# A change to a kernel

A Trainium2 kernel in Tile. Each change is traced through the code before it is run; then its result is given, and at the end why.

## The inputs

From the reference program:

~~~python
kernel_name = 'mk_prb_d1_jaxref_r4_e43d69'
_drawn_inputs = setup_inputs
def setup_inputs(seed: int=0):
    np.random.seed(seed)
    _w = jnp.asarray
    def _L0_attn_setup():
        import jax, jax.numpy as jnp
        import numpy as np
        import math
        D_MODEL = 256
        NUM_HEADS = 16
        D_HEAD = D_MODEL // NUM_HEADS
        N_FREQ = D_HEAD // 2 + 1
        COMPRESSION_RATIO = 0.5
        def _spectral_filter(t, mask):
            tf = jnp.fft.rfft(t, axis=-1)
            tf = tf * mask
            return jnp.fft.irfft(tf, n=t.shape[-1], axis=-1).astype(t.dtype)
        key = jax.random.key(seed)
        k_x, k_qkv, k_out, k_b, k_m = jax.random.split(key, 5)
        B, S = (2, 512)
        x = jax.random.normal(k_x, (B, S, D_MODEL), dtype=jnp.float32)
        w_qkv = jax.random.normal(k_qkv, (D_MODEL, 3 * D_MODEL), dtype=jnp.float32) / math.sqrt(D_MODEL)
        w_out = jax.random.normal(k_out, (D_MODEL, D_MODEL), dtype=jnp.float32) / math.sqrt(D_MODEL)
        b_out = jax.random.normal(k_b, (D_MODEL,), dtype=jnp.float32) * 0.01
        init_logit = math.log(COMPRESSION_RATIO / (1.0 - COMPRESSION_RATIO))
        mask_logits = init_logit + 0.1 * jax.random.normal(k_m, (N_FREQ,), dtype=jnp.float32)
        return {'x': x, 'w_qkv': w_qkv, 'w_out': w_out, 'b_out': b_out, 'mask_logits': mask_logits}
    _L0_attn_in = _L0_attn_setup()
    def _L0_ffn_setup():
        import jax, jax.numpy as jnp
        import numpy as np
        import math
        BETA = 0.9
        THRESHOLD = 1.0
        NUM_STEPS = 5
        ALPHA = 2.0
        @jax.custom_vjp
        def spike_fn(u):
            return (u > 0).astype(u.dtype)
        def _spike_fwd(u):
            return (spike_fn(u), u)
        def _spike_bwd(u, g):
            s = jnp.pi / 2.0 * ALPHA * u
            return (g * (ALPHA / 2.0) / (1.0 + s * s),)
        spike_fn.defvjp(_spike_fwd, _spike_bwd)
        key = jax.random.key(seed)
        k1, k2, k3 = jax.random.split(key, 3)
        n_embd = 256
        x = jax.random.normal(k1, (4, 512, n_embd), dtype=jnp.float32)
        W_fc = jax.random.normal(k2, (4 * n_embd, n_embd), dtype=jnp.float32) / math.sqrt(n_embd)
        W_proj = jax.random.normal(k3, (n_embd, 4 * n_embd), dtype=jnp.float32) / math.sqrt(4 * n_embd)
        return {'x': x, 'W_fc': W_fc, 'W_proj': W_proj}
    _L0_ffn_in = _L0_ffn_setup()
    _d = {'L0_attn_x': _L0_attn_in['x'], 'L0_attn_w_qkv': _L0_attn_in['w_qkv'], 'L0_attn_w_out': _L0_attn_in['w_out'], 'L0_attn_b_out': _L0_attn_in['b_out'], 'L0_attn_mask_logits': _L0_attn_in['mask_logits'], 'L0_ffn_W_fc': _L0_ffn_in['W_fc'], 'L0_ffn_W_proj': _L0_ffn_in['W_proj']}
    _x0 = _d['L0_attn_x']
    _d['L0_attn_x'] = jax.random.normal(jax.random.fold_in(jax.random.key(seed), 1), (2, 2048, 256), dtype=_x0.dtype)
    del _x0
    return _d
def setup_inputs(seed=0):
    import zlib
    import numpy as np
    out = dict(_drawn_inputs(seed))
    spreads = {}
    factors = {'L0_attn_b_out': 7.009, 'L0_attn_mask_logits': 35.705}
    for name, (base, spread) in spreads.items():
        noise = np.random.default_rng([zlib.crc32(name.encode()), seed]).standard_normal(out[name].shape)
        drawn = base * np.exp(spread * noise) if base else spread * noise
        out[name] = jnp.asarray(drawn.astype(out[name].dtype))
    for name, factor in factors.items():
        out[name] = (out[name] * factor).astype(out[name].dtype)
    return out
~~~

## The kernel

This version passes the check below.

~~~python
from contextlib import ExitStack
import concourse.bass as bass
import concourse.tile as tile
from concourse import mybir
from concourse.bass import ds
from concourse.masks import make_identity
from concourse._compat import with_exitstack
F32 = mybir.dt.float32
F32R = mybir.dt.float32r
BF16 = mybir.dt.bfloat16
I32 = mybir.dt.int32
AF = mybir.ActivationFunctionType
ALU = mybir.AluOpType
AX = mybir.AxisListType
PSUM = bass.MemoryType.PSUM
DRAM = bass.MemoryType.DRAM
P = 128
B, S, D = 2, 2048, 256
H, DH = 16, 16
FF = 4 * D
NBLK = B * S // 512
NFP = FF // 256
VW = H * 17 + 15
EPS = 1e-5
MSLACK = 0.505
MLIMIT_BITS = 0x42000000
@with_exitstack
def tile_spectral_attention_spiking_ffn(
    ctx: ExitStack,
    tc: tile.TileContext,
    x: bass.AP,
    wqk_t: bass.AP,
    wv: bass.AP,
    w_out: bass.AP,
    b_out: bass.AP,
    logits: bass.AP,
    wfc_t: bass.AP,
    wpr_t: bass.AP,
    dft: bass.AP,
    pick: bass.AP,
    blk: bass.AP,
    out: bass.AP,
):
    nc = tc.nc
    V, A, G, T, SP = nc.vector, nc.scalar, nc.gpsimd, nc.tensor, nc.sync
    ORDERED = {T.engine, A.engine, V.engine}
    def f(t):
        return t.bitcast(F32)
    const = ctx.enter_context(tc.tile_pool(name="const", bufs=1))
    dram = ctx.enter_context(tc.tile_pool(name="dram", bufs=1, space=DRAM))
    ps2 = ctx.enter_context(tc.tile_pool(name="ps2", bufs=3, space=PSUM))
    ps1 = ctx.enter_context(tc.tile_pool(name="ps1", bufs=1, space=PSUM))
    def psum2():
        return ps2.tile([P, 2, 512], F32, tag="ps2", name="ps2")
    def psum1(tag):
        return ps1.tile([P, 512], F32, tag=tag, name=tag)
    qkh = [dram.tile([4 * P, S], F32, tag=f"qkh{b}", name=f"qkh{b}") for b in range(B)]
    qkl = [dram.tile([4 * P, S], F32, tag=f"qkl{b}", name=f"qkl{b}") for b in range(B)]
    mhl = [dram.tile([H, 2, S], F32, tag=f"mhl{b}", name=f"mhl{b}") for b in range(B)]
    xtd = dram.tile([D, B * S], F32, tag="xtd", name="xtd")
    resd = dram.tile([B * S, D], F32, tag="resd", name="resd")
    atd = [[dram.tile([H, DH + 1, 1024], F32, tag=f"atd{b}{h}", name=f"atd{b}{h}") for h in range(2)]
           for b in range(B)]
    ident = const.tile([P, P], F32, tag="ident", name="ident")
    make_identity(nc, ident)
    vaug = [const.tile([P, S // P, VW], F32, tag=f"vaug{b}", name=f"vaug{b}") for b in range(B)]
    bias_o = const.tile([P, D], F32, tag="bias_o", name="bias_o")
    wo_h = const.tile([P, 2, D], F32R, tag="wo_h", name="wo_h")
    wo_l = const.tile([P, 2, D], F32R, tag="wo_l", name="wo_l")
    wfc_h = const.tile([P, 2, FF], F32R, tag="wfc_h", name="wfc_h")
    wfc_l = const.tile([P, 2, FF], F32R, tag="wfc_l", name="wfc_l")
    wpr_h = const.tile([P, 8, D], F32R, tag="wpr_h", name="wpr_h")
    wpr_l = const.tile([P, 8, D], F32R, tag="wpr_l", name="wpr_l")
    y0 = [const.tile([P, 512], F32, tag=f"y0{i}", name=f"y0{i}") for i in range(2)]
    qst = [const.tile([P, 1024], F32R, tag=f"qst{i}", name=f"qst{i}") for i in range(2)]
    kst = [const.tile([P, S], F32R, tag=f"kst{i}", name=f"kst{i}") for i in range(2)]
    wa = tc.alloc_tile_pool(name="wa", bufs=1)
    wk = tc.alloc_tile_pool(name="wk", bufs=2)
    def load_x(n):
        t = wk.tile([P, 4, D], F32, tag="x", name="x", bufs=3)
        SP.dma_start(t[:], x[n * 512:(n + 1) * 512, :].rearrange("(t p) d -> p t d", p=P))
        return t
    ordered = tc.manual_schedule(engines=ORDERED)
    ordered.__enter__()
    xs = {0: load_x(0)}
    lg = wa.tile([9, 1], F32, tag="lg", name="lg")
    A.dma_start(lg[:], logits[:])
    pk = wa.tile([9, P], F32, tag="pk", name="pk")
    A.dma_start(pk[:], pick[:])
    gd = wa.tile([P, P], F32, tag="gd", name="gd")
    A.dma_start(gd[:], dft[:])
    wraw = wk.tile([P, 4, D], F32, tag="h0", name="wraw")
    SP.dma_start(wraw[:], wqk_t.rearrange("(m p) d -> p m d", p=P))
    bkf = wa.tile([P, 32], F32, tag="bkf", name="bkf")
    A.dma_start(bkf[:], blk[:])
    A.activation(lg[:], lg[:], AF.Exp, scale=-1.0)
    V.tensor_scalar(lg[:], lg[:], 1.0, None, ALU.add)
    V.reciprocal(lg[:], lg[:])
    pm = psum1("acc")
    T.matmul(pm[:, 0:1], pk[:], lg[:], start=True, stop=True)
    mg = wa.tile([P, P], F32, tag="mg", name="mg")
    mk = wa.tile([P, 1], F32, tag="mk", name="mk")
    V.tensor_copy(mk[:], pm[:, 0:1])
    V.tensor_scalar(mg[:], gd[:], mk[:], None, ALU.mult)
    pm = psum1("misc")
    T.matmul(pm[:, :P], gd[:], mg[:], start=True, stop=True)
    cf = wa.tile([P, P], F32, tag="cf", name="cf")
    V.tensor_copy(cf[:], pm[:, :P])
    bk = wa.tile([P, 32], BF16, tag="bk", name="bk")
    V.tensor_copy(bk[:], bkf[:])
    wqk_h = wa.tile([P, 2, 512], F32R, tag="wqk_h", name="wqk_h")
    wqk_l = wa.tile([P, 2, 512], F32R, tag="wqk_l", name="wqk_l")
    pw = psum2()
    for c in range(2):
        for m in range(4):
            T.matmul(pw[:, c, m * P:(m + 1) * P], wraw[:, m, c * P:(c + 1) * P], cf[:],
                     start=(m == 0), stop=(m == 3), skip_group_check=True)
    A.copy(wqk_h[:], pw[:])
    V.tensor_tensor(wqk_l[:], pw[:], f(wqk_h[:]), ALU.subtract)
    def load_split(src, hi, lo):
        raw = wk.tile([P, 4, D], F32, tag="h0", name="wraw").rearrange("p a b -> p (a b)")
        raw = raw[:, :src.shape[1] * src.shape[2]].rearrange("p (a b) -> p a b", a=src.shape[1])
        SP.dma_start(raw, src)
        A.copy(hi, raw)
        G.tensor_tensor(lo, raw, f(hi), ALU.subtract)
    wv_h = wa.tile([P, 2, D], F32R, tag="wv_h", name="wv_h")
    wv_l = wa.tile([P, 2, D], F32R, tag="wv_l", name="wv_l")
    def layernorm(n):
        xt = xs.pop(n)
        st = wk.tile([P, 4, 6], F32, tag="st", name="st")
        mv = wk.tile([P, 4, 2], F32, tag="mv", name="mv")
        for t in range(4):
            V.bn_stats(st[:, t, :], xt[:, t, :])
            V.bn_aggr(mv[:, t, :], st[:, t, :])
        sm = wk.tile([P, 4, 4], F32, tag="sm", name="sm")
        var, rt, t1, nm = sm[:, 0, :], sm[:, 1, :], sm[:, 2, :], sm[:, 3, :]
        V.tensor_scalar(var, mv[:, :, 1], EPS, None, ALU.add)
        A.activation(rt, var, AF.Sqrt)
        V.tensor_scalar(nm, mv[:, :, 0], -1.0, None, ALU.mult)
        V.reciprocal(rt, rt)
        V.tensor_tensor(t1, rt, rt, ALU.mult)
        V.tensor_tensor(t1, t1, var, ALU.mult)
        V.tensor_scalar(t1, t1, -0.5, 1.5, ALU.mult, ALU.add)
        V.tensor_tensor(rt, rt, t1, ALU.mult)
        for t in range(4):
            (V if n == 0 else G).tensor_scalar(xt[:, t, :], xt[:, t, :], nm[:, t:t + 1], rt[:, t:t + 1],
                            ALU.add, ALU.mult)
        return xt
    def transpose_x(n, xt):
        pt = psum2()
        for c in range(2):
            for t in range(4):
                T.transpose(pt[:, c, t * P:(t + 1) * P], xt[:, t, c * P:(c + 1) * P], ident[:])
        xh = wk.tile([P, 2, 512], F32R, tag="xh", name="xh")
        xl = wk.tile([P, 2, 512], F32R, tag="xl", name="xl")
        A.copy(xh[:], pt[:])
        V.tensor_tensor(xl[:], pt[:], f(xh[:]), ALU.subtract)
        if n < NBLK - 1:
            xf = wk.tile([P, 2, 512], F32, tag="xf", name="xf", bufs=1)
            G.tensor_tensor(xf[:], f(xh[:]), f(xl[:]), ALU.add)
            SP.dma_start(xtd[:, n * 512:(n + 1) * 512].rearrange("(c p) t -> p c t", p=P), xf[:])
        return xh, xl
    nq = {}
    fm = wa.tile([64, B], F32, tag="fm", name="fm")
    def qk(n, xh, xl):
        b, blkn = n // 4, n % 4
        sq = wk.tile([P, 4, 512], BF16, tag="sq", name="sq", bufs=1)
        for o in range(2):
            pq = psum2()
            for i in range(2):
                m = 2 * o + i
                k = 0
                for c in range(2):
                    for w, r in ((wqk_h, xh), (wqk_l, xh), (wqk_h, xl)):
                        T.matmul(pq[:, i, :], w[:, c, m * P:(m + 1) * P], r[:, c, :],
                                 start=(k == 0), stop=(k == 5))
                        k += 1
            hi = wk.tile([P, 2, 512], F32R, tag="qh", name="qh", bufs=3)
            lo = wk.tile([P, 2, 512], F32R, tag="ql", name="ql", bufs=3)
            A.copy(hi[:], pq[:])
            A.activation(sq[:, 2 * o:2 * o + 2, :], pq[:], AF.Square)
            V.tensor_tensor(lo[:], pq[:], f(hi[:]), ALU.subtract)
            for dst, src in ((qkh[b], hi), (qkl[b], lo)):
                SP.dma_start(
                    dst[o * 256:(o + 1) * 256, blkn * 512:(blkn + 1) * 512].rearrange(
                        "(m p) t -> p m t", p=P), f(src[:]))
        return sq
    def norms(n, sq):
        b, blkn = n // 4, n % 4
        if blkn == 0:
            nq[b] = (wa.tile([64, 4, 512], F32, tag="nq", name="nq"),
                     wa.tile([P, 4], F32, tag=f"nm{b}", name="nm"))
        pn = psum1("acc")
        for m in range(4):
            T.matmul(pn[m * 32:(m + 1) * 32, :], bk[:], sq[:, m, :], start=True, stop=True)
        V.tensor_copy(nq[b][0][:, blkn, :], pn[0:64, :])
        V.tensor_reduce(nq[b][1][:, blkn:blkn + 1], pn[:], AX.X, ALU.max)
    def offsets(b):
        nqb, nmb = nq[b]
        top = wk.tile([P, 2], F32, tag="top", name="top")
        V.tensor_reduce(top[:, 0:1], nmb[:], AX.X, ALU.max)
        pk1 = psum1("acc")
        T.matmul(pk1[0:64, 0:1], ident[:, 64:128], top[:, 0:1], start=True, stop=True)
        V.tensor_copy(top[0:64, 1:2], pk1[0:64, 0:1])
        V.tensor_scalar(fm[:, b:b + 1], top[0:64, 0:1], top[0:64, 1:2], MSLACK, ALU.add, ALU.mult)
        m = nqb.rearrange("p a b -> p (a b)")
        for j in range(2):
            part = m[:, j * 1024:(j + 1) * 1024]
            G.tensor_scalar(part, part, top[0:64, 1:2], MSLACK, ALU.add, ALU.mult)
            hi = wk.tile([P, 2, 512], F32R, tag="qh", name="mh", bufs=3).rearrange("p a b -> p (a b)")
            lo = wk.tile([P, 2, 512], F32R, tag="ql", name="ml", bufs=3).rearrange("p a b -> p (a b)")
            G.tensor_scalar(hi[0:64], part, 1.0, 0.0, ALU.mult, ALU.add)
            G.tensor_tensor(lo[0:64], part, f(hi[0:64]), ALU.subtract)
            for o in range(2):
                for c, src in enumerate((hi, lo)):
                    SP.dma_start(mhl[b][o * 8:(o + 1) * 8, c, j * 1024:(j + 1) * 1024],
                                 f(src[o * 32:o * 32 + 8, :]))
    def vproj(n, xh, xl):
        b, blkn = n // 4, n % 4
        pv = psum2()
        for t in range(4):
            k = 0
            for c in range(2):
                for w, r in ((wv_h, xh), (wv_l, xh), (wv_h, xl)):
                    T.matmul(pv[:, t // 2, (t % 2) * D:(t % 2 + 1) * D],
                             r[:, c, t * P:(t + 1) * P], w[:, c, :],
                             start=(k == 0 and t % 2 == 0), stop=(k == 5 and t % 2 == 1),
                             skip_group_check=True)
                    k += 1
        va = vaug[b][:, blkn * 4:(blkn + 1) * 4, :H * 17].rearrange(
            "p t (h d) -> p t h d", d=17)[:, :, :, :DH]
        A.copy(va, pv.rearrange("p a (t h d) -> p (a t) h d", t=2, d=DH))
    def fc(xh, xl, fp):
        ph = psum2()
        for i in range(2):
            k = 0
            fo = (2 * fp + i) * P
            for c in range(2):
                for w, r in ((wfc_h, xh), (wfc_l, xh), (wfc_h, xl)):
                    T.matmul(ph[:, i, :], w[:, c, fo:fo + P], r[:, c, :],
                             start=(k == 0), stop=(k == 5))
                    k += 1
        h = wk.tile([P, 2, 512], F32, tag="h0", name="h")
        hh = wk.tile([P, 2, 512], F32R, tag="qh", name="hh", bufs=3)
        hl = wk.tile([P, 2, 512], F32R, tag="ql", name="hl", bufs=3)
        A.activation(h[:], ph[:], AF.Relu)
        V.tensor_tensor(h[:], h[:], h[:], ALU.mult)
        A.copy(hh[:], h[:])
        V.tensor_tensor(hl[:], h[:], f(hh[:]), ALU.subtract)
        return hh, hl
    def proj(yb, fp, hh, hl):
        for t in range(4):
            for i in range(2):
                fo = 2 * fp + i
                for k, (h, w) in enumerate(((hh, wpr_h), (hh, wpr_l), (hl, wpr_h))):
                    T.matmul(yb[t // 2][:, (t % 2) * D:(t % 2 + 1) * D],
                             h[:, i, t * P:(t + 1) * P], w[:, fo, :],
                             start=(fo == 0 and k == 0 and t % 2 == 0),
                             stop=(fo == 7 and k == 2 and t % 2 == 1),
                             skip_group_check=True)
    groups = [(b, hf, pr) for b in range(B) for hf in range(2) for pr in range(H // 2)]
    def load_offsets(gi):
        b, hf, pr = groups[gi]
        for i in range(2):
            SP.dma_start(f(qst[gi % 2][i * 64 + 48:i * 64 + 50, :]),
                         mhl[b][2 * pr + i, :, hf * 1024:(hf + 1) * 1024])
    def load_stacks(gi):
        b, hf, pr = groups[gi]
        q, k = f(qst[gi % 2][:]), f(kst[gi % 2][:])
        for i in range(2):
            r = (2 * pr + i) * DH
            for j, (qs, ks) in enumerate(((qkh[b], qkh[b]), (qkl[b], qkh[b]), (qkh[b], qkl[b]))):
                o = i * 64 + j * DH
                SP.dma_start(q[o:o + DH, :], qs[r:r + DH, hf * 1024:(hf + 1) * 1024])
                SP.dma_start(k[o:o + DH, :], ks[256 + r:256 + r + DH, :])
    xs[1] = load_x(1)
    xn = {0: layernorm(0)}
    load_split(wv.rearrange("(c p) n -> p c n", p=P), wv_h[:], wv_l[:])
    xs[2] = load_x(2)
    xn[1] = layernorm(1)
    for b in range(B):
        G.memset(vaug[b][:, :, H * 17:], 1.0)
        G.memset(vaug[b][:, :, :H * 17].rearrange("p t (h d) -> p t h d", d=17)[:, :, :, DH], 1.0)
    xt = transpose_x(0, xn.pop(0))
    vproj(0, *xt)
    for n in range(NBLK):
        xh, xl = xt
        if n + 2 < NBLK:
            xn[n + 2] = layernorm(n + 2)
        if n + 3 < NBLK:
            xs[n + 3] = load_x(n + 3)
        if n == NBLK - 2:
            A.preload_act_table(AF.Exp)
        sq = qk(n, xh, xl)
        if n + 1 < NBLK:
            xt = transpose_x(n + 1, xn.pop(n + 1))
        if n > 0:
            vproj(n, xh, xl)
        norms(n, sq)
        if n == 0:
            for i in range(2):
                G.memset(f(qst[i][:]), 0.0)
                G.memset(f(kst[i][:]), -1.0)
        if n in (1, 2):
            c = n - 1
            load_split(wfc_t[c * P:(c + 1) * P, :].rearrange("p (c f) -> p c f", c=1),
                       wfc_h[:, c:c + 1, :], wfc_l[:, c:c + 1, :])
        if n in (3, 4):
            c = n - 3
            load_split(wpr_t[c * 512:(c + 1) * 512, :].rearrange("(f p) d -> p f d", p=P),
                       wpr_h[:, 4 * c:4 * c + 4, :], wpr_l[:, 4 * c:4 * c + 4, :])
        if n == 5:
            load_split(w_out.rearrange("(c p) n -> p c n", p=P), wo_h[:], wo_l[:])
            SP.dma_start(bias_o[:], b_out.partition_broadcast(P))
        if n == 3:
            offsets(0)
            load_stacks(0)
            load_offsets(0)
    pend = [(0, *fc(*xt, 0))]
    offsets(1)
    pend.append((1, *fc(*xt, 1)))
    fx = wa.tile([64, 2], F32, tag="fx", name="fx")
    V.tensor_reduce(fx[:, 0:1], fm[:], AX.X, ALU.max)
    pf = psum1("misc")
    T.transpose(pf[0:1, 0:64], fx[:, 0:1], ident[0:64, 0:64])
    V.tensor_reduce(fx[0:1, 1:2], pf[0:1, 0:64], AX.X, ALU.max)
    pend.append((2, *fc(*xt, 2)))
    top = nc.values_load(fx[0:1, 1:2].bitcast(I32))
    yb = [psum1("acc"), psum1("misc")]
    proj(yb, *pend.pop(0))
    pend.append((3, *fc(*xt, 3)))
    while pend:
        proj(yb, *pend.pop(0))
    for i in range(2):
        V.tensor_copy(y0[i][:], yb[i][:])
    ordered.__exit__(None, None, None)
    wk.release()
    wa.release()
    with tc.If(top > MLIMIT_BITS):
        with tc.tile_pool(name="gp", bufs=1) as gp:
            q = gp.tile([P, S], F32R, tag="q", name="q")
            k = gp.tile([P, S], F32R, tag="k", name="k")
            mx = gp.tile([P, S // P, 2], F32, tag="mx", name="mx")
            mm = gp.tile([P, S // P], F32, tag="mm", name="mm")
            mmh = gp.tile([P, S // P], F32R, tag="mmh", name="mmh")
            mml = gp.tile([P, S // P], F32R, tag="mml", name="mml")
            V.memset(f(q[:]), 0.0)
            V.memset(f(k[:]), 0.0)
            for b in range(B):
                with tc.For_i(0, H, 1) as h:
                    for j, (qs, ks) in enumerate(((qkh, qkh), (qkl, qkh), (qkh, qkl))):
                        SP.dma_start(f(q[j * DH:(j + 1) * DH, :]), qs[b][ds(h * DH, DH), :])
                        SP.dma_start(f(k[j * DH:(j + 1) * DH, :]), ks[b][ds(h * DH + 256, DH), :])
                    for t in range(S // P):
                        for c in range(2):
                            pp = psum2()
                            for i in range(2):
                                kc = (2 * c + i) * 512
                                T.matmul(pp[:, i, :], q[:, t * P:(t + 1) * P], k[:, kc:kc + 512],
                                         start=True, stop=True)
                            V.tensor_reduce(mx[:, t, c:c + 1], pp[:], AX.XY, ALU.max)
                    V.tensor_reduce(mm[:], mx[:], AX.X, ALU.max)
                    V.tensor_copy(mmh[:], mm[:])
                    V.tensor_tensor(mml[:], mm[:], f(mmh[:]), ALU.subtract)
                    for c, src in enumerate((mmh, mml)):
                        with nc.allow_non_contiguous_dma(reason="row maxima"):
                            SP.dma_start(mhl[b][ds(h, 1), c, :].rearrange("o (t p) -> p (o t)", p=P),
                                         f(src[:]))
        load_offsets(0)
    wb = ctx.enter_context(tc.tile_pool(name="wb", bufs=2))
    ctx.enter_context(tc.manual_schedule(engines=ORDERED))
    prob, acc = {}, {}
    dve = []
    def scores(k, j):
        gi, c = divmod(k, S // P)
        sc = psum2()
        for i in range(2):
            r = slice(i * 64, (i + 1) * 64)
            T.matmul(sc[:, i, :], kst[gi % 2][r, c * P:(c + 1) * P],
                     qst[gi % 2][r, j * 512:(j + 1) * 512], start=True, stop=True)
        p = wb.tile([P, 2, 512], F32, tag="prob", name="prob", bufs=8)
        A.activation(p[:], sc[:], AF.Exp)
        prob[k, j] = p
    def values(k):
        gi, c = divmod(k, S // P)
        b, hf, pr = groups[gi]
        if c == 0:
            acc[gi] = psum1("acc")
        for j in range(2):
            p = prob.pop((k, j))
            for i in range(2):
                ct = 2 * j + i
                h = 2 * pr + i
                T.matmul(acc[gi][ct * 32:(ct + 1) * 32, :], vaug[b][:, c, h * 17:h * 17 + 32],
                         p[:, i, :], start=(c == 0), stop=(c == S // P - 1))
        if c == S // P - 1:
            o = wb.tile([P, 512], F32, tag="o", name="o")
            V.tensor_copy(o[:], acc.pop(gi)[:])
            for ct in range(4):
                j, i = divmod(ct, 2)
                SP.dma_start(atd[b][hf][2 * pr + i, :, j * 512:(j + 1) * 512],
                             o[ct * 32:ct * 32 + DH + 1, :])
            done.add(gi)
    done, stored = set(), set()
    def spikes(s, y):
        xx = wb.tile([P, 2, D], F32, tag="xx", name="xx")
        SP.dma_start(xx[:], x[s * 256:(s + 1) * 256, :].rearrange("(t p) d -> p t d", p=P))
        xv = xx.rearrange("p t d -> p (t d)")
        n = wb.tile([P, 512], F32, tag="n", name="n", bufs=1)
        st = {"mem": y}
        def first():
            V.tensor_scalar(n[:], y[:], 1.0, None, ALU.is_gt)
        def charge():
            st["u"] = wb.tile([P, 512], F32, tag="u", name="u", bufs=1)
            V.scalar_tensor_tensor(st["u"][:], st["mem"][:], 0.9, y[:], ALU.mult, ALU.add)
        def reset():
            nm = wb.tile([P, 512], F32, tag="mem", name="mem")
            V.scalar_tensor_tensor(nm[:], st["mem"][:], 1.0, st["u"][:], ALU.is_gt, ALU.subtract,
                                   reverse1=True)
            st["mem"] = nm
        def count():
            V.scalar_tensor_tensor(n[:], st["mem"][:], 1.0, n[:], ALU.is_gt, ALU.add)
        def last():
            V.scalar_tensor_tensor(xv, n[:], 0.2, xv, ALU.mult, ALU.add)
        def store():
            V.tensor_tensor(xx[:], xx[:], bias_o.unsqueeze(1).to_broadcast([P, 2, D]), ALU.add)
            SP.dma_start(resd[s * 256:(s + 1) * 256, :].rearrange("(t p) d -> p t d", p=P), xx[:])
            stored.add(s)
        return [first] + [charge, reset, count] * 4 + [last, store]
    def load_xt(s):
        t = wb.tile([P, 2, 256], F32, tag="xt", name="xt")
        SP.dma_start(t[:], xtd[:, s * 256:(s + 1) * 256].rearrange("(c p) t -> p c t", p=P))
        return t
    def split(t):
        xh = wb.tile([P, 2, 256], F32R, tag="xh", name="xh", bufs=1)
        xl = wb.tile([P, 2, 256], F32R, tag="xl", name="xl", bufs=1)
        G.tensor_scalar(xh[:], t[:], 1.0, 0.0, ALU.mult, ALU.add)
        G.tensor_tensor(xl[:], t[:], f(xh[:]), ALU.subtract)
        return xh, xl
    xtn = {}
    def feed_forward(s, nxt):
        if s not in xtn:
            xtn[s] = split(load_xt(s))
        xh, xl = xtn.pop(s)
        if nxt is not None:
            raw = load_xt(nxt)
        hs = []
        late = None
        for fp in range(NFP):
            ph = psum1("misc")
            for i in range(2):
                k = 0
                fo = (2 * fp + i) * P
                for c in range(2):
                    for w, r in ((wfc_h, xh), (wfc_l, xh), (wfc_h, xl)):
                        T.matmul(ph[:, i * 256:(i + 1) * 256], w[:, c, fo:fo + P], r[:, c, :],
                                 start=(k == 0 and i == 0), stop=(k == 5 and i == 1),
                                 skip_group_check=True)
                        k += 1
                    if c == 0 or i == 0:
                        yield 3, False
            h = wb.tile([P, 512], F32, tag="h", name="h")
            hh = wb.tile([P, 2, 256], F32R, tag=f"hh{fp}", name="hh", bufs=1)
            hl = wb.tile([P, 2, 256], F32R, tag=f"hl{fp}", name="hl", bufs=1)
            V.tensor_scalar(h[:], ph[:], 0.0, None, ALU.max)
            if late is not None:
                late()
            G.tensor_tensor(h[:], h[:], h[:], ALU.mult)
            G.tensor_scalar(hh.rearrange("p a b -> p (a b)"), h[:], 1.0, 0.0, ALU.mult, ALU.add)
            def late(h=h, hh=hh, hl=hl):
                V.tensor_tensor(hl.rearrange("p a b -> p (a b)"), h[:],
                                f(hh.rearrange("p a b -> p (a b)")), ALU.subtract)
            hs.append((hh, hl))
            yield 3, True
        if nxt is not None:
            xtn[nxt] = split(raw)
        yield from slot()
        yp = psum1("misc")
        for fo in range(8):
            hh, hl = hs[fo // 2]
            for t in range(2):
                for k, (h, w) in enumerate(((hh, wpr_h), (hh, wpr_l), (hl, wpr_h))):
                    T.matmul(yp[:, t * D:(t + 1) * D], h[:, fo % 2, t * P:(t + 1) * P], w[:, fo, :],
                             start=(fo == 0 and k == 0 and t == 0),
                             stop=(fo == 7 and k == 2 and t == 1), skip_group_check=True)
                if fo < 7 or t == 0:
                    yield 3, False
            if fo == 0:
                late()
        y = wb.tile([P, 512], F32, tag="y", name="y")
        V.tensor_copy(y[:], yp[:])
        dve.extend(spikes(s, y))
        yield 3, True
    def load_attention(b, hf, q):
        at = wb.tile([P, 2, 256], F32, tag="at", name="at")
        sm = wb.tile([P, 2, 256], F32, tag="sm", name="sm")
        rs = wb.tile([P, 2, D], F32, tag="rs", name="rs")
        tk = slice(q * 256, (q + 1) * 256)
        for c in range(2):
            src = atd[b][hf][c * 8:(c + 1) * 8, :, tk]
            SP.dma_start(at[:, c, :], src[:, 0:DH, :])
            SP.dma_start(sm[:, c, :], src[:, DH:DH + 1, :].to_broadcast([8, DH, 256]))
        row = b * S + hf * 1024 + q * 256
        SP.dma_start(rs[:], resd[row:row + 256, :].rearrange("(t p) d -> p t d", p=P))
        return at, sm, rs
    def normalize(at, sm):
        ah = wb.tile([P, 2, 256], F32R, tag="ah", name="ah", bufs=1)
        al = wb.tile([P, 2, 256], F32R, tag="al", name="al", bufs=1)
        return ah, al, [
            lambda: V.reciprocal(sm[:], sm[:]),
            lambda: V.tensor_tensor(at[:], at[:], sm[:], ALU.mult),
            lambda: V.tensor_copy(ah[:], at[:]),
            lambda: V.tensor_tensor(al[:], at[:], f(ah[:]), ALU.subtract),
        ]
    def out_proj(b, hf, q, ah, al, rs, po):
        for t in range(2):
            k = 0
            for c in range(2):
                for a, w in ((ah, wo_h), (ah, wo_l), (al, wo_h)):
                    T.matmul(po[:, t * D:(t + 1) * D], a[:, c, t * P:(t + 1) * P], w[:, c, :],
                             start=(k == 0 and t == 0), stop=(k == 5 and t == 1),
                             skip_group_check=True)
                    k += 1
                if t == 0 or c == 0:
                    yield 3, False
        rv = rs.rearrange("p t d -> p (t d)")
        V.tensor_tensor(rv, po, rv, ALU.add)
        row = b * S + hf * 1024 + q * 256
        SP.dma_start(out[row:row + 256, :].rearrange("(t p) d -> p t d", p=P), rs[:])
        yield 3, True
    outs = [(b, hf, q) for b in range(B) for hf in range(2) for q in range(4)]
    ready = []
    def prepare():
        b, hf, q = outs[0]
        if groups.index((b, hf, H // 2 - 1)) not in done or (b * 2 + hf) * 4 + q not in stored:
            return
        at, sm, rs = load_attention(*outs.pop(0))
        ah, al, ops = normalize(at, sm)
        dve[:0] = [lambda: None] * 3 + ops
        ready.append((b, hf, q, ah, al, rs))
    def slot():
        if ready:
            yield from out_proj(*ready.pop(0), psum1("misc")[:])
        if outs:
            prepare()
    def side():
        order = list(range(2 * NBLK - 2))
        for n, s in enumerate(order):
            yield from feed_forward(s, order[n + 1] if n + 1 < len(order) else None)
            yield from slot()
    LAG = 2
    NPAIR = len(groups) * (S // P)
    RATE = 3.0
    for i in range(2):
        dve.extend(spikes(2 * NBLK - 2 + i, y0[i]))
    stream = side()
    credit = 0.0
    for k in range(NPAIR + LAG):
        gi, c = divmod(k, S // P)
        if k < NPAIR:
            if c == 0 and gi + 1 < len(groups):
                load_stacks(gi + 1)
                load_offsets(gi + 1)
            for j in range(2):
                scores(k, j)
            credit += RATE
            while credit > 0 and stream is not None:
                step = next(stream, None)
                if step is None:
                    stream = None
                    break
                credit -= step[0]
                if step[1]:
                    break
        if k >= LAG:
            values(k - LAG)
        if dve:
            dve.pop(0)()
    while stream is not None and next(stream, None) is not None:
        pass
    while dve:
        dve.pop(0)()
    while outs or ready:
        if not ready:
            prepare()
            while dve:
                dve.pop(0)()
        for _ in out_proj(*ready.pop(0), psum2()[:, 0, :]):
            pass
def _constants():
    import numpy as np
    n = np.arange(DH)
    rows, freq = [], []
    for k in range(DH // 2 + 1):
        edge = k in (0, DH // 2)
        rows.append(np.cos(2 * np.pi * k * n / DH) * np.sqrt((1 if edge else 2) / DH))
        freq.append(k)
        if not edge:
            rows.append(np.sin(2 * np.pi * k * n / DH) * np.sqrt(2 / DH))
            freq.append(k)
    dft = np.kron(np.eye(P // DH), np.array(rows)).astype(np.float32)
    pick = np.zeros((DH // 2 + 1, P), np.float32)
    pick[np.tile(freq, P // DH), np.arange(P)] = 0.5
    blk = np.zeros((P, 32), np.float32)
    blk[np.arange(P), np.arange(P) // DH] = 1.0
    return dft, pick, blk
def kernel(L0_attn_x, L0_attn_w_qkv, L0_attn_w_out, L0_attn_b_out, L0_attn_mask_logits,
           L0_ffn_W_fc, L0_ffn_W_proj):
    import numpy as np
    import concourse.bacc as bacc
    from concourse.bass_utils import run_bass_kernel_spmd
    dft, pick, blk = _constants()
    c = np.ascontiguousarray
    wqkv = np.asarray(L0_attn_w_qkv)
    arrays = {
        "x": c(np.asarray(L0_attn_x).reshape(B * S, D)),
        "wqk_t": c(wqkv[:, :2 * D].T),
        "wv": c(wqkv[:, 2 * D:]),
        "w_out": c(np.asarray(L0_attn_w_out)),
        "b_out": c(np.asarray(L0_attn_b_out)),
        "logits": c(np.asarray(L0_attn_mask_logits).reshape(DH // 2 + 1, 1)),
        "wfc_t": c(np.asarray(L0_ffn_W_fc).T),
        "wpr_t": c(np.asarray(L0_ffn_W_proj).T),
        "dft": dft,
        "pick": pick,
        "blk": blk,
    }
    nc = bacc.Bacc("TRN2", target_bir_lowering=False, num_devices=1)
    args = [nc.dram_tensor(n, a.shape, F32, kind="ExternalInput").ap() for n, a in arrays.items()]
    args.append(nc.dram_tensor("out", (B * S, D), F32, kind="ExternalOutput").ap())
    with tile.TileContext(nc) as tc:
        tile_spectral_attention_spiking_ffn(tc, *args)
    r = run_bass_kernel_spmd(nc, [arrays], core_ids=[0])
    return r.results[0]["out"].reshape(B, S, D)
~~~

## The check

Each version is built for the chip and then run in the instruction-level simulator with its race detector on. The run must end, and the outputs must be finite and agree with the reference within bounds. A version can fail by a data race, a semaphore race, a deadlock, NaN or inf, wrong values, a read of memory that it has not written, or a refusal by the build. The simulator fills memory that was never written with NaN and refuses most reads of bytes that still belong to an earlier tile. Tile gives a tile its slot at its first write; tiles of one tag take their slots in the order in which the code first writes them, while other ready work may be reordered; a deadlock over slots is found when the kernel is built.

## Change 1, to the kernel above

~~~diff
--- before.py
+++ after.py
@@ -43,7 +43,7 @@
 ):
     nc = tc.nc
     V, A, G, T, SP = nc.vector, nc.scalar, nc.gpsimd, nc.tensor, nc.sync
-    ORDERED = {T.engine, A.engine, V.engine}
+    ORDERED = {T.engine, A.engine, V.engine, G.engine, SP.engine}
     def f(t):
         return t.bitcast(F32)
     const = ctx.enter_context(tc.tile_pool(name="const", bufs=1))
@@ -91,41 +91,13 @@
     A.dma_start(gd[:], dft[:])
     wraw = wk.tile([P, 4, D], F32, tag="h0", name="wraw")
     SP.dma_start(wraw[:], wqk_t.rearrange("(m p) d -> p m d", p=P))
+    wvr = wk.tile([P, 4, D], F32, tag="h0", name="wraw")
+    SP.dma_start(wvr[:, 0:2, :], wv.rearrange("(c p) n -> p c n", p=P))
+    xs[1] = load_x(1)
     bkf = wa.tile([P, 32], F32, tag="bkf", name="bkf")
-    A.dma_start(bkf[:], blk[:])
-    A.activation(lg[:], lg[:], AF.Exp, scale=-1.0)
-    V.tensor_scalar(lg[:], lg[:], 1.0, None, ALU.add)
-    V.reciprocal(lg[:], lg[:])
-    pm = psum1("acc")
-    T.matmul(pm[:, 0:1], pk[:], lg[:], start=True, stop=True)
-    mg = wa.tile([P, P], F32, tag="mg", name="mg")
-    mk = wa.tile([P, 1], F32, tag="mk", name="mk")
-    V.tensor_copy(mk[:], pm[:, 0:1])
-    V.tensor_scalar(mg[:], gd[:], mk[:], None, ALU.mult)
-    pm = psum1("misc")
-    T.matmul(pm[:, :P], gd[:], mg[:], start=True, stop=True)
-    cf = wa.tile([P, P], F32, tag="cf", name="cf")
-    V.tensor_copy(cf[:], pm[:, :P])
-    bk = wa.tile([P, 32], BF16, tag="bk", name="bk")
-    V.tensor_copy(bk[:], bkf[:])
-    wqk_h = wa.tile([P, 2, 512], F32R, tag="wqk_h", name="wqk_h")
-    wqk_l = wa.tile([P, 2, 512], F32R, tag="wqk_l", name="wqk_l")
-    pw = psum2()
-    for c in range(2):
-        for m in range(4):
-            T.matmul(pw[:, c, m * P:(m + 1) * P], wraw[:, m, c * P:(c + 1) * P], cf[:],
-                     start=(m == 0), stop=(m == 3), skip_group_check=True)
-    A.copy(wqk_h[:], pw[:])
-    V.tensor_tensor(wqk_l[:], pw[:], f(wqk_h[:]), ALU.subtract)
-    def load_split(src, hi, lo):
-        raw = wk.tile([P, 4, D], F32, tag="h0", name="wraw").rearrange("p a b -> p (a b)")
-        raw = raw[:, :src.shape[1] * src.shape[2]].rearrange("p (a b) -> p a b", a=src.shape[1])
-        SP.dma_start(raw, src)
-        A.copy(hi, raw)
-        G.tensor_tensor(lo, raw, f(hi), ALU.subtract)
-    wv_h = wa.tile([P, 2, D], F32R, tag="wv_h", name="wv_h")
-    wv_l = wa.tile([P, 2, D], F32R, tag="wv_l", name="wv_l")
-    def layernorm(n):
+    SP.dma_start(bkf[:], blk[:])
+    xs[2] = load_x(2)
+    def layernorm(n, eng):
         xt = xs.pop(n)
         st = wk.tile([P, 4, 6], F32, tag="st", name="st")
         mv = wk.tile([P, 4, 2], F32, tag="mv", name="mv")
@@ -143,9 +115,34 @@
         V.tensor_scalar(t1, t1, -0.5, 1.5, ALU.mult, ALU.add)
         V.tensor_tensor(rt, rt, t1, ALU.mult)
         for t in range(4):
-            (V if n == 0 else G).tensor_scalar(xt[:, t, :], xt[:, t, :], nm[:, t:t + 1], rt[:, t:t + 1],
-                            ALU.add, ALU.mult)
+            eng.tensor_scalar(xt[:, t, :], xt[:, t, :], nm[:, t:t + 1], rt[:, t:t + 1],
+                              ALU.add, ALU.mult)
         return xt
+    A.activation(lg[:], lg[:], AF.Exp, scale=-1.0)
+    V.tensor_scalar(lg[:], lg[:], 1.0, None, ALU.add)
+    V.reciprocal(lg[:], lg[:])
+    pm = psum1("acc")
+    T.matmul(pm[:, 0:1], pk[:], lg[:], start=True, stop=True)
+    mg = wa.tile([P, P], F32, tag="mg", name="mg")
+    mk = wa.tile([P, 1], F32, tag="mk", name="mk")
+    V.tensor_copy(mk[:], pm[:, 0:1])
+    V.tensor_scalar(mg[:], gd[:], mk[:], None, ALU.mult)
+    pm = psum1("misc")
+    T.matmul(pm[:, :P], gd[:], mg[:], start=True, stop=True)
+    xn = {0: layernorm(0, V)}
+    cf = wa.tile([P, P], F32, tag="cf", name="cf")
+    A.copy(cf[:], pm[:, :P])
+    def split_raw(raw, hi, lo):
+        A.copy(hi, raw)
+        G.tensor_tensor(lo, raw, f(hi), ALU.subtract)
+    def load_split(src, hi, lo):
+        raw = wk.tile([P, 4, D], F32, tag="h0", name="wraw").rearrange("p a b -> p (a b)")
+        raw = raw[:, :src.shape[1] * src.shape[2]].rearrange("p (a b) -> p a b", a=src.shape[1])
+        SP.dma_start(raw, src)
+        return lambda: split_raw(raw, hi, lo)
+    wv_h = wa.tile([P, 2, D], F32R, tag="wv_h", name="wv_h")
+    wv_l = wa.tile([P, 2, D], F32R, tag="wv_l", name="wv_l")
+    bk = wa.tile([P, 32], BF16, tag="bk", name="bk")
     def transpose_x(n, xt):
         pt = psum2()
         for c in range(2):
@@ -155,14 +152,14 @@
         xl = wk.tile([P, 2, 512], F32R, tag="xl", name="xl")
         A.copy(xh[:], pt[:])
         V.tensor_tensor(xl[:], pt[:], f(xh[:]), ALU.subtract)
-        if n < NBLK - 1:
-            xf = wk.tile([P, 2, 512], F32, tag="xf", name="xf", bufs=1)
-            G.tensor_tensor(xf[:], f(xh[:]), f(xl[:]), ALU.add)
-            SP.dma_start(xtd[:, n * 512:(n + 1) * 512].rearrange("(c p) t -> p c t", p=P), xf[:])
         return xh, xl
+    def store_x(n, xh, xl):
+        xf = wk.tile([P, 2, 512], F32, tag="xf", name="xf", bufs=1)
+        G.tensor_tensor(xf[:], f(xh[:]), f(xl[:]), ALU.add)
+        SP.dma_start(xtd[:, n * 512:(n + 1) * 512].rearrange("(c p) t -> p c t", p=P), xf[:])
     nq = {}
     fm = wa.tile([64, B], F32, tag="fm", name="fm")
-    def qk(n, xh, xl):
+    def qk(n, xh, xl, between):
         b, blkn = n // 4, n % 4
         sq = wk.tile([P, 4, 512], BF16, tag="sq", name="sq", bufs=1)
         for o in range(2):
@@ -184,37 +181,41 @@
                 SP.dma_start(
                     dst[o * 256:(o + 1) * 256, blkn * 512:(blkn + 1) * 512].rearrange(
                         "(m p) t -> p m t", p=P), f(src[:]))
+            if o == 0:
+                between()
         return sq
     def norms(n, sq):
         b, blkn = n // 4, n % 4
         if blkn == 0:
-            nq[b] = (wa.tile([64, 4, 512], F32, tag="nq", name="nq"),
-                     wa.tile([P, 4], F32, tag=f"nm{b}", name="nm"))
+            nq[b] = ([], wa.tile([P, 4], F32, tag=f"nm{b}", name="nm"))
+        if blkn % 2 == 0:
+            nq[b][0].append(wk.tile([64, 2, 512], F32, tag="nq", name="nq", bufs=3))
         pn = psum1("acc")
         for m in range(4):
             T.matmul(pn[m * 32:(m + 1) * 32, :], bk[:], sq[:, m, :], start=True, stop=True)
-        V.tensor_copy(nq[b][0][:, blkn, :], pn[0:64, :])
+        V.tensor_copy(nq[b][0][-1][:, blkn % 2, :], pn[0:64, :])
         V.tensor_reduce(nq[b][1][:, blkn:blkn + 1], pn[:], AX.X, ALU.max)
-    def offsets(b):
-        nqb, nmb = nq[b]
-        top = wk.tile([P, 2], F32, tag="top", name="top")
-        V.tensor_reduce(top[:, 0:1], nmb[:], AX.X, ALU.max)
+    tops = {}
+    def offsets_1(b):
+        tops[b] = wk.tile([P, 2], F32, tag="top", name="top")
+        V.tensor_reduce(tops[b][:, 0:1], nq[b][1][:], AX.X, ALU.max)
+    def offsets_2(b):
+        top = tops[b]
         pk1 = psum1("acc")
         T.matmul(pk1[0:64, 0:1], ident[:, 64:128], top[:, 0:1], start=True, stop=True)
         V.tensor_copy(top[0:64, 1:2], pk1[0:64, 0:1])
         V.tensor_scalar(fm[:, b:b + 1], top[0:64, 0:1], top[0:64, 1:2], MSLACK, ALU.add, ALU.mult)
-        m = nqb.rearrange("p a b -> p (a b)")
-        for j in range(2):
-            part = m[:, j * 1024:(j + 1) * 1024]
-            G.tensor_scalar(part, part, top[0:64, 1:2], MSLACK, ALU.add, ALU.mult)
-            hi = wk.tile([P, 2, 512], F32R, tag="qh", name="mh", bufs=3).rearrange("p a b -> p (a b)")
-            lo = wk.tile([P, 2, 512], F32R, tag="ql", name="ml", bufs=3).rearrange("p a b -> p (a b)")
-            G.tensor_scalar(hi[0:64], part, 1.0, 0.0, ALU.mult, ALU.add)
-            G.tensor_tensor(lo[0:64], part, f(hi[0:64]), ALU.subtract)
-            for o in range(2):
-                for c, src in enumerate((hi, lo)):
-                    SP.dma_start(mhl[b][o * 8:(o + 1) * 8, c, j * 1024:(j + 1) * 1024],
-                                 f(src[o * 32:o * 32 + 8, :]))
+    def offsets_3(b, j):
+        part = nq[b][0][j].rearrange("p a b -> p (a b)")
+        hi = wk.tile([P, 2, 512], F32R, tag="mh", name="mh", bufs=1).rearrange("p a b -> p (a b)")
+        lo = wk.tile([P, 2, 512], F32R, tag="ml", name="ml", bufs=1).rearrange("p a b -> p (a b)")
+        G.tensor_scalar(part, part, tops[b][0:64, 1:2], MSLACK, ALU.add, ALU.mult)
+        G.tensor_scalar(hi[0:64], part, 1.0, 0.0, ALU.mult, ALU.add)
+        G.tensor_tensor(lo[0:64], part, f(hi[0:64]), ALU.subtract)
+        for o in range(2):
+            for c, src in enumerate((hi, lo)):
+                SP.dma_start(mhl[b][o * 8:(o + 1) * 8, c, j * 1024:(j + 1) * 1024],
+                             f(src[o * 32:o * 32 + 8, :]))
     def vproj(n, xh, xl):
         b, blkn = n // 4, n % 4
         pv = psum2()
@@ -273,57 +274,78 @@
                 o = i * 64 + j * DH
                 SP.dma_start(q[o:o + DH, :], qs[r:r + DH, hf * 1024:(hf + 1) * 1024])
                 SP.dma_start(k[o:o + DH, :], ks[256 + r:256 + r + DH, :])
-    xs[1] = load_x(1)
-    xn = {0: layernorm(0)}
-    load_split(wv.rearrange("(c p) n -> p c n", p=P), wv_h[:], wv_l[:])
-    xs[2] = load_x(2)
-    xn[1] = layernorm(1)
+    xt = transpose_x(0, xn.pop(0))
+    wqk_h = wa.tile([P, 2, 512], F32R, tag="wqk_h", name="wqk_h")
+    wqk_l = wa.tile([P, 2, 512], F32R, tag="wqk_l", name="wqk_l")
+    pw = psum2()
+    for c in range(2):
+        for m in range(4):
+            T.matmul(pw[:, c, m * P:(m + 1) * P], wraw[:, m, c * P:(c + 1) * P], cf[:],
+                     start=(m == 0), stop=(m == 3), skip_group_check=True)
+    A.copy(wqk_h[:], pw[:])
+    V.tensor_tensor(wqk_l[:], pw[:], f(wqk_h[:]), ALU.subtract)
+    V.tensor_copy(bk[:], bkf[:])
+    split_raw(wvr[:, 0:2, :], wv_h[:], wv_l[:])
+    xn[1] = layernorm(1, G)
     for b in range(B):
         G.memset(vaug[b][:, :, H * 17:], 1.0)
         G.memset(vaug[b][:, :, :H * 17].rearrange("p t (h d) -> p t h d", d=17)[:, :, :, DH], 1.0)
-    xt = transpose_x(0, xn.pop(0))
-    vproj(0, *xt)
+    weights = {
+        0: [(wfc_t[c * P:(c + 1) * P, :].rearrange("p (c f) -> p c f", c=1),
+             wfc_h[:, c:c + 1, :], wfc_l[:, c:c + 1, :]) for c in range(2)],
+        2: [(wpr_t[c * 512:(c + 1) * 512, :].rearrange("(f p) d -> p f d", p=P),
+             wpr_h[:, 4 * c:4 * c + 4, :], wpr_l[:, 4 * c:4 * c + 4, :]) for c in range(2)],
+        4: [(w_out.rearrange("(c p) n -> p c n", p=P), wo_h[:], wo_l[:])],
+    }
+    later = []
     for n in range(NBLK):
         xh, xl = xt
-        if n + 2 < NBLK:
-            xn[n + 2] = layernorm(n + 2)
+        def between():
+            if n + 2 < NBLK:
+                xn[n + 2] = layernorm(n + 2, G)
+            if n + 2 == NBLK - 1:
+                A.preload_act_table(AF.Exp)
+        sq = qk(n, xh, xl, between)
         if n + 3 < NBLK:
             xs[n + 3] = load_x(n + 3)
-        if n == NBLK - 2:
-            A.preload_act_table(AF.Exp)
-        sq = qk(n, xh, xl)
+        if n < NBLK - 1:
+            store_x(n, xh, xl)
+        if n == 4:
+            offsets_2(0)
+        if n in (4, 5):
+            offsets_3(0, n - 4)
         if n + 1 < NBLK:
             xt = transpose_x(n + 1, xn.pop(n + 1))
-        if n > 0:
             vproj(n, xh, xl)
-        norms(n, sq)
+            norms(n, sq)
+        else:
+            norms(n, sq)
+            offsets_1(1)
+            vproj(n, xh, xl)
+        if n == 3:
+            offsets_1(0)
+        for step in later:
+            step()
+        later = [load_split(*w) for w in weights.get(n, ())]
         if n == 0:
             for i in range(2):
                 G.memset(f(qst[i][:]), 0.0)
                 G.memset(f(kst[i][:]), -1.0)
-        if n in (1, 2):
-            c = n - 1
-            load_split(wfc_t[c * P:(c + 1) * P, :].rearrange("p (c f) -> p c f", c=1),
-                       wfc_h[:, c:c + 1, :], wfc_l[:, c:c + 1, :])
-        if n in (3, 4):
-            c = n - 3
-            load_split(wpr_t[c * 512:(c + 1) * 512, :].rearrange("(f p) d -> p f d", p=P),
-                       wpr_h[:, 4 * c:4 * c + 4, :], wpr_l[:, 4 * c:4 * c + 4, :])
         if n == 5:
-            load_split(w_out.rearrange("(c p) n -> p c n", p=P), wo_h[:], wo_l[:])
             SP.dma_start(bias_o[:], b_out.partition_broadcast(P))
-        if n == 3:
-            offsets(0)
+        if n == 6:
             load_stacks(0)
             load_offsets(0)
-    pend = [(0, *fc(*xt, 0))]
-    offsets(1)
-    pend.append((1, *fc(*xt, 1)))
+    offsets_2(1)
     fx = wa.tile([64, 2], F32, tag="fx", name="fx")
     V.tensor_reduce(fx[:, 0:1], fm[:], AX.X, ALU.max)
+    pend = [(0, *fc(*xt, 0))]
+    offsets_3(1, 0)
+    offsets_3(1, 1)
     pf = psum1("misc")
     T.transpose(pf[0:1, 0:64], fx[:, 0:1], ident[0:64, 0:64])
     V.tensor_reduce(fx[0:1, 1:2], pf[0:1, 0:64], AX.X, ALU.max)
+    pend.append((1, *fc(*xt, 1)))
     pend.append((2, *fc(*xt, 2)))
     top = nc.values_load(fx[0:1, 1:2].bitcast(I32))
     yb = [psum1("acc"), psum1("misc")]
~~~

### Trace

1. The diff in order.
- `ORDERED` gains `G.engine` and `SP.engine`, for both manual-schedule regions.
- Prologue: `wvr` (tag h0) and `load_x(1)`, `load_x(2)` move early; `bkf` goes through SP.
- `layernorm` takes an engine; `cf` is copied by A from the misc bank.
- `load_split` returns its split as a lambda; `store_x` leaves `transpose_x`; `qk` calls `between()`.
- `nq` moves to wk (3 buffers of [64,2,512]); `offsets` becomes three parts; `mh`/`ml` get own tags, one buffer each.
- The main loop is reordered, with `weights`/`later`; `load_stacks(0)` moves to n=6. The tail order changes.

2. Space. Const in bytes: ident 512, vaug 2×18368, bias 1024, wo 4096, wfc 16384, wpr 16384, y0 4096, qst 8192, kst 16384: 103808. wa: pk, gd, mg, cf 2048; bkf 128; bk 64; wqk 8192; wv 4096; six small tiles about 192: 14720. wk: x 12288, h0 8192, st/mv/sm 384, xh and xl 16384, xf 4096, sq 4096, qh and ql 24576, top 64, nq 12288, mh and ml 8192: 90560. The total is 209088. The Trainium skill's SBUF page gives about 208 KiB usable, 212992. About 3.9 KB remains. PSUM stays 3×2+2 = 8 banks.

3. Prologue order. `pm` misc is written by T from `mg`; V then runs `layernorm(0, V)`, whose `rt` needs A's Sqrt; A then runs `A.copy(cf[:], pm[:, :P])`. A's order is Exp, Sqrt, cf copy, xh copy. Could A and V block each other? Sqrt needs only `var`, written by V before it; the cf copy needs T, which needs the earlier `mg`. No cycle, and `pm` is not rebound in between. ScalarE may read PSUM. `wraw` is read after `cf`; `bk` is written before `norms(0)`; `wvr[:, 0:2, :]` is exactly the part loaded.

4. With all engines in order, a slot deadlock needs a first write that precedes, in program order, the last use of the tile whose slot it takes, or that is in the same instruction as that last use. Tag x, 3 slots: `load_x(3)` at n=0 takes x0, last read by `transpose_x(0)` earlier. `load_x(4)` at n=1 takes x1, read by `transpose_x(1)` at n=0. `load_x(7)` at n=4 takes x4, read by `transpose_x(4)` at n=3. `between` at n=0 pops xs[2], at n=1 xs[3], at n=5 xs[7]; all exist.

5. Tag h0, 2 slots: wraw and wvr are fully used before the two raws at n=0. Those are consumed by `later` at n=1. n=2 loads two, used at n=3; n=4 loads one, used at n=5. Each `step()` runs before new loads, and each lambda holds its own call's `raw`, `hi`, `lo`. `fc` comes after n=7, so every weight is written by then.

6. Tags xh/xl, 2 slots: `transpose_x(n+1)` at iteration n takes the slot of block n-1, whose last reader is `vproj(n-1)` or `store_x(n-1)` in the preceding iteration. At n=7 no new transpose occurs, so `xt` still holds block 7 for `fc`. `sq` is read by `norms` before the next `qk`. `xf` is reused only after its earlier DMA on SP.

7. Tag nq, 3 slots: tiles at n=0, 2, 4, 6. The fourth takes slot one. Is its last reader earlier? `offsets_3(0, 0)` runs at n=4, so yes. `offsets_3(0, 1)` at n=5 uses the n=2 tile. `nq[b][0][-1][:, blkn % 2, :]` fills both halves before any read. `nq[1]` is made at n=4 without touching `nq[0]`. `offsets_1(0)` follows `norms(3)`; `offsets_1(1)` follows `norms(7)`; all four nm columns exist. The acc bank of `offsets_2(0)` comes after `norms(3)` is read out.

8. mh/ml: single slots. The second `offsets_3` write on G waits for four DMAs already placed on SP, so there is no cycle. Only rows 0:64 are written; DMAs read 0:8 and 32:40. `load_offsets(0)` at n=6 reads mhl[0] columns 0:1024, written at n=4. `load_stacks(0)` reads qkh[0]/qkl[0], finished at n=3. qst/kst memsets are at n=0. Tile tracks these DRAM tiles, so the SP reads wait on completion.

9. Tail. `fm` gets column 1 in `offsets_2(1)` before the reduce into fx; misc is read out before `yb` takes it. qh holds fc 0, 1, 2; the fourth comes after `proj` of the first. The Exp preload at n=5 comes after `layernorm(7)`, the last Sqrt; the later Square, Relu and copies were run under that preload already, apart from block 5's second half and block 6's transposes, and the builder tracks tables per activation.

10. Second region, SP and G now ordered. xx has 2 slots and its DMA is emitted in `spikes`. Two calls precede the loop; 15 closures each, 30 in all. `feed_forward` yields 16 times for fc and 16 for proj, one per k, so the third `spikes` comes at k=31. By then 31 pops have been made, beyond the first `store` at pop 15. Later calls are at least 32 trips apart, against 15 closures plus at most 14 from two `prepare` calls; the queue does not grow.

11. xt/xh: `split(raw)` on G writes single-buffered xh after all fc matmuls of s were emitted. `hh{fp}` is rewritten after proj of s. h, 2 slots: `late` for fp 0 runs in fp 1, before fp 2's first write. at/sm/rs: `slot` consumes `ready` before `prepare`, leaving one live set. atd and resd reads require `done` and `stored`, set at emission, so they follow their writers on SP.

12. Weighing. The riskiest new access is the fourth nq tile at n=6 under full ordering, closed by `offsets_3(0, n - 4)` at n=4; next is the third xx load on ordered SP, closed by the k=31 count. The sum leaves 3.9 KB, a small residual risk of a refusal. The arithmetic is unchanged in value. The forecast is that the version passes.

Verdict before the run: it passes the check (chance of passing: 84 in 100).

### Result

The version passed the check.

## Why change 1 passed

A near version deadlocked:

~~~text
DeadlockException: Deadlock detected!
Tile nq_825 (needed by I-832, InstTensorCopy from kernel.py::195) is waiting for a slot of tag 'nq' (without tag= or offset=, a tile's tag is its name) of pool 'wa' (bufs=1); all of that tag's slots are held by nq_328.
Tile ps2_926 (needed by I-927, InstMatmult from kernel.py::225) is waiting for a slot of tag 'ps2' (without tag= or offset=, a tile's tag is its name) of pool 'ps2' (bufs=3); all of that tag's slots are held by ps2_837, ps2_881, ps2_913.
If the tiles on a line above must be live at the same time, raise bufs= for their tag or give some of them another tag.
  line 652, in kernel: with tile.TileContext(nc) as tc:
~~~

From that version to this one:

~~~diff
--- before.py
+++ after.py
@@ -188,10 +188,11 @@
         b, blkn = n // 4, n % 4
         if blkn == 0:
-            nq[b] = (wa.tile([64, 4, 512], F32, tag="nq", name="nq"),
-                     wa.tile([P, 4], F32, tag=f"nm{b}", name="nm"))
+            nq[b] = ([], wa.tile([P, 4], F32, tag=f"nm{b}", name="nm"))
+        if blkn % 2 == 0:
+            nq[b][0].append(wk.tile([64, 2, 512], F32, tag="nq", name="nq", bufs=3))
         pn = psum1("acc")
         for m in range(4):
             T.matmul(pn[m * 32:(m + 1) * 32, :], bk[:], sq[:, m, :], start=True, stop=True)
-        V.tensor_copy(nq[b][0][:, blkn, :], pn[0:64, :])
+        V.tensor_copy(nq[b][0][-1][:, blkn % 2, :], pn[0:64, :])
         V.tensor_reduce(nq[b][1][:, blkn:blkn + 1], pn[:], AX.X, ALU.max)
     tops = {}
@@ -206,5 +207,5 @@
         V.tensor_scalar(fm[:, b:b + 1], top[0:64, 0:1], top[0:64, 1:2], MSLACK, ALU.add, ALU.mult)
     def offsets_3(b, j):
-        part = nq[b][0].rearrange("p a b -> p (a b)")[:, j * 1024:(j + 1) * 1024]
+        part = nq[b][0][j].rearrange("p a b -> p (a b)")
         hi = wk.tile([P, 2, 512], F32R, tag="mh", name="mh", bufs=1).rearrange("p a b -> p (a b)")
         lo = wk.tile([P, 2, 512], F32R, tag="ml", name="ml", bufs=1).rearrange("p a b -> p (a b)")
~~~

The easiest place to break was the `nq` buffer under full ordering. `norms(4)` starts batch 1's row sums at n=4, while `offsets_3(0, n - 4)` still reads batch 0's at n=4 and n=5.

In the near version each batch had one [64, 4, 512] tile in `wa` with one slot. Its message says nq_825, wanted by an InstTensorCopy, waits for the slot held by nq_328. That fits `V.tensor_copy(nq[b][0][:, blkn, :], pn[0:64, :])` at n=4. The slot is freed only after `offsets_3(0, 1)` at n=5. On ordered G that step stands behind `layernorm(7, G)` from `between()`, which needs V's statistics, and V is stopped at the copy: a cycle. The ps2 line is likely a consequence, since filled ps2 tiles await reads behind the stalled V.

The passing version uses half-size tiles, `wk.tile([64, 2, 512], F32, tag="nq", name="nq", bufs=3)`, first written at n=0, 2, 4 and 6. The n=4 tile has a free third slot. Only the n=6 tile needs a used one, and the n=0 tile's last read, `offsets_3(0, 0)`, was written at n=4. The n=2 tile stays live until n=5 undisturbed.

The rule comes from the stated slot behaviour and the message: on ordered engines, the last use of the old tile must not depend on work behind the new tile's first write.

On a chip. No chip run of this version is shown, and a pass in the simulator leaves that open.

The trace in hindsight. Step 7 decided it: four `nq` tiles, three slots, and `offsets_3(0, 0)` at n=4 ahead of the n=6 write.

Step 10 is false in "By then 31 pops have been made". Only 30 closures exist before k=31, so the pops at k=0 to 29 empty `dve`, and k=30 pops nothing. The first `store` at pop 15 still comes well before the third `xx` load.

Step 9 is false in "apart from block 5's second half and block 6's transposes". The A copies of `vproj(5)` and of the w_out `split_raw` at n=5 also now follow the Exp preload.

Its "the builder tracks tables per activation" names no source; the Trainium skill's page "ScalarE: Activation LUTs" says that a compiler pass puts a table load before every activation that needs one. The pass settles the space doubt left by the small margin, and the slot doubts for this build.

To carry over. When G and SP join the ordered engines and a consumer is delayed past the next batch's producer, list each tag's first writes and check that the last reader of the tile whose slot is reused does not wait behind that write.
